# A change to a kernel

A Trainium2 kernel in raw Bass. Each change is traced through the code before it is run; then its result is given, and at the end why.

## The inputs

From the reference program:

~~~python
kernel_name = 'mk_prb_d2_jaxref_r8_d66a27'
~~~

The reference program's inputs, by name, type and shape:

~~~text
L0_attn_x: float32 [4, 1024, 128]
L0_attn_w_qkv: float32 [384, 128]
L0_attn_w_proj: float32 [128, 128]
L0_attn_b_proj: float32 [128]
L0_attn_w_dwc: float32 [128, 3]
L0_attn_b_dwc: float32 [128]
L0_ffn_W_fc: float32 [512, 128]
L0_ffn_W_proj: float32 [128, 512]
L1_attn_norm_scale: float32 [128]
L1_attn_Wq: float32 [128, 128]
L1_attn_Wk: float32 [128, 128]
L1_attn_Wv: float32 [128, 128]
L1_attn_Wo: float32 [128, 128]
L1_ffn_w_gate: float32 [352, 128]
L1_ffn_w_up: float32 [352, 128]
L1_ffn_w_down: float32 [128, 352]
~~~

## The kernel

This version passes the check below. Parts that the changes do not touch are left out, as marked.

~~~python
from contextlib import ExitStack
import numpy as np
import concourse.bass as bass
from concourse import mybir
ALU = mybir.AluOpType
ACT = mybir.ActivationFunctionType
AX_X = mybir.AxisListType.X
F32 = mybir.dt.float32
BF16 = mybir.dt.bfloat16
I32 = mybir.dt.int32
P = 128
B, T, C = 4, 1024, 128
H, D = 16, 8
TT = T // P
CT = 4
NCH = TT // CT
W = CT * P
F0 = 512
FB = F0 // P
I1 = 352
I1P = 384
IB = I1P // P
IH = I1 // 2
BLK = 16
# ... lines 25 to 27 left out
NBW = 6 * P // BLK + I1 // BLK
HG = 4
G = H // HG
NG = B * G
KA = 96
# ... lines 33 to 42 left out
ONE_PAIR = float(np.uint32(0x3F803F80).view(np.float32))
AREA = 31600
# ... lines 45 to 65 left out
def build(nc, x, wqkvT, wp0T, bp0, wdwc, bdwc, wfcT, wpfT, nscale, wq, wk, wv, wo, wgu, wd,
          ident_d, blockones_d, headsel_d, cossin_d, strip_d, out):
    ctx = ExitStack()
    with ctx:
        def sb(name, shape, dt=F32):
            return ctx.enter_context(nc.sbuf_tensor(name, shape, dt))
        def sem(name):
            return ctx.enter_context(nc.semaphore(name))
        qparts = nc.dram_tensor("qparts", [B * H, 3 * D, T], BF16, kind="Internal").ap()
        kparts = nc.dram_tensor("kparts", [B * H, 3 * D, T], BF16, kind="Internal").ap()
        w_qkv = sb("w_qkv", [P, 3 * C])
        w_p0 = sb("w_p0", [P, C])
        w_conv = sb("w_conv", [P, 3, C])
        dwc = sb("dwc", [P, 3])
        dwb = sb("dwb", [P, 1])
        dwb_wide = sb("dwb_wide", [P, P])
        bp_wide = sb("bp_wide", [P, C])
        bias0 = sb("bias0", [P, C])
        w_fc = sb("w_fc", [P, F0])
        w_pf = sb("w_pf", [P, FB, C])
        nsc = sb("nsc", [P, 1])
        w_q = sb("w_q", [P, C])
        w_k = sb("w_k", [P, C])
        w_v = sb("w_v", [P, C])
        w_o = sb("w_o", [P, C])
        ws = sb("ws", [P, 4, C])
        ws_v = sb("ws_v", [P, C])
        w_gu = sb("w_gu", [P, 6 * P])
        w_d = sb("w_d", [P, IB, C])
        ident = sb("ident", [P, P])
        identb = sb("identb", [P, P], BF16)
        bones = sb("bones", [P, P])
        hsel = sb("hsel", [P, H])
        cossin = sb("cossin", [P, 2, T])
        strip = sb("strip", [P, T])
# ... lines 101 to 106 left out
        area = sb("area", [P, AREA])
        class Layout:
            def __init__(self):
                self.at = 0
            def __call__(self, shape, dt=F32):
                n = int(np.prod(shape)) * (2 if dt == BF16 else 4) // 4
                flat = area[:, self.at:self.at + n]
                self.at += n
                assert self.at <= AREA, self.at
# ... lines 116 to 123 left out
        qst = [stacks([HG, T], BF16) for _ in range(2)]
        kst = [stacks([HG, T], BF16) for _ in range(2)]
        w1 = Layout()
        w1.at = stacks.at
# ... lines 128 to 135 left out
        ve2 = w1([TT])
        ms2 = w1([TT])
        r3 = w1([TT])
# ... lines 139 to 145 stand in the diff
        s1 = w1([CT * 2 * H])
        r1 = w1([CT * 2 * H])
        s3 = w1([CT, H])
# ... lines 149 to 151 left out
        h0 = w1([FB, W])
        drive = w1([CT, C])
        cnt = w1([CT, C])
        ksum = w1([1])
# ... lines 156 to 161 left out
        rope_at = w1.at
        rc = w1([2, W])
        rsn = w1([2, W])
        qkr_at = w1.at
        qkr = w1([NCH, 2, W])
        hm = w1([2, W])
        parts = w1([NCH, 2, 3, W], BF16)
        w0 = Layout()
# ... lines 170 to 175 stand in the diff
        vg = [w2([TT, HG, 32]) for _ in range(2)]
        mx = w2([2, CT, HG])
        mres = w2([CT, HG])
# ... lines 179 to 196 left out
        assert w2.at <= qkr_at
# ... lines 198 to 200 left out
        def blocks(flat, nb):
            return flat.rearrange("p (k e) -> p k e", k=nb)
        PA = ctx.enter_context(nc.psum_tensor("PA", [P, 4, 512], F32))
# ... lines 204 to 211 stand in the diff
        setup_act = sem("setup_act")
        x_in = sem("x_in")
        dve_chain = sem("dve_chain")
# ... lines 215 to 222 left out
        xn_ready = sem("xn_ready")
# ... lines 224 to 226 left out
        qk_taken = sem("qk_taken")
        v0_taken = sem("v0_taken")
# ... lines 229 to 279 left out
        p2_const = sem("p2_const")
# ... lines 281 to 297 left out
        gu_taken = sem("gu_taken")
        x2_ready = sem("x2_ready")
        xr_ready = sem("xr_ready")
# ... lines 301 to 307 stand in the diff
        POOL_LINKS = G_LINKS * B + 2
        STEPS = ([(0, s) for s in range(CT)] +
                 [(1, s) for z in range(CT) for s in (z, CT + z)])
# ... lines 311 to 340 left out
        def phase1_over(eng):
            eng.wait_ge(v1_ready, 1 + NCH * B)
            eng.wait_ge(v1_taken, 1 + NCH * B)
            eng.wait_ge(rope_taken, 1 + 2 * NCH * B)
            eng.wait_ge(rope_added, 1 + NCH * B)
# ... lines 346 to 353 left out
        def batches(eng, batch):
            batch(0, None)
            with eng.Fori(0, B - 1) as i:
                batch(i + 1, i)
            batch(None, B - 1)
        from_one = [drive_ready, v1_taken, xaT_ready, qT0_ready, qk_taken, v0_taken, rope_taken, cnt_ready, x1_ready,
# ... lines 360 to 363 left out
        class Chain:
            def __init__(self, eng, s):
                self.eng, self.s, self.base, self.n = eng, s, 0, 0
            def link(self, ins):
                self.n += 1
                ins.then_inc(self.s, 1)
                self.eng.wait_ge(self.s, self.base + self.n)
        @block.sync
# ... lines 372 to 382 stand in the diff
                         wgu.rearrange("(b p) k -> p b k", p=P)).then_inc(weights_in, 16)
            sp.dma_start(wblk[:, 48:NBW, :].rearrange("p k e -> p (k e)"), wd).then_inc(weights_in, 16)
            sp.dma_start(cossin[:, :, :], cossin_d).then_inc(weights_in, 16)
            sp.dma_start(bp_wide[:, :], bp0.broadcast_to([P, C])).then_inc(weights_in, 16)
            for b in range(1, B):
                sp.wait_ge(x_in, 16 * b)
                sp.dma_start(x_all[:, TT * b:TT * (b + 1), :],
                             x[b].rearrange("(n p) c -> p n c", p=P)).then_inc(x_in, 16)
            def store_parts(b):
                for c in range(NCH):
                    sp.wait_ge(parts_ready, 1 + 2 * (NCH * b + c + 1))
                    for z, scratch in ((0, qparts), (1, kparts)):
                        dst = scratch[bass.ds(b * H, H), :, c * W:(c + 1) * W]
                        for r in range(3):
                            sp.dma_start(dst[:, r * D:(r + 1) * D, :],
                                         parts[:, c, z, r, :]).then_inc(parts_out, 16)
            with sp.Fori(0, B - 1) as b:
                store_parts(b)
            def load_stack(n, par):
                for dst, src, moves in ((qst[par], qparts, ((0, 0, D), (D, 0, 2 * D), (3 * D, 0, 3 * D))),
                                        (kst[par], kparts, ((0, D, 2 * D), (2 * D, 2 * D, D), (3 * D, 0, 3 * D)))):
                    for row, part, rows in moves:
                        heads = src[bass.ds(n * HG, HG), part:part + rows, :]
                        sp.dma_start(dst[row:row + rows, :, :], heads.rearrange("h r t -> r h t")).then_inc(stage_in, 16)
            def load_m(n, par, c):
                sp.wait_ge(mT_ready, 2 * n + c + 1)
                sp.dma_start(qst[par][KA:KM, :, c * W:(c + 1) * W], mT[0:3 * HG, c, :]).then_inc(m_in, 16)
            sp.wait_ge(p2_const, 2)
            sp.wait_ge(parts_out, 1 + 96 * NCH * (B - 1))
            load_stack(0, 0)
            store_parts(B - 1)
            load_m(0, 0, 0)
            sp.wait_ge(parts_out, 1 + 96 * NCH * B)
            def sp_group(n, par, first, final):
                if not final:
                    if not first:
                        sp.wait_ge(scored, NP_ * n)
# ... lines 420 to 423 left out
            groups(sp, sp_group)
            with sp.Fori(0, NK // 2) as h:
                for z in range(2):
                    k = 2 * h + z
                    sp.wait_ge(xo_ready, 1 + k + 1)
                    sp.dma_start(out.rearrange("b (k i p) c -> p (b k) i c", p=P, i=CT)[:, bass.ds(k, 1), :, :],
# ... lines 430 to 450 stand in the diff
                last.then_inc(ready, 1)
            def turn_xn(a, c):
# ... lines 453 to 463 left out
            def qkv(a, c, z):
                r = CT // 2 * (NCH * a + c) + z
                pe.wait_ge(qk_taken, 1 + r)
                pe.wait_ge(v0_taken, 1 + r)
                for i in range(2):
                    t0 = (c * CT + 2 * z + i) * P
                    last = mm(PA[:, i, 0:3 * C], xnT[:, t0:t0 + P], w_qkv[:, :], start=True, stop=True)
# ... lines 471 to 488 left out
            def kv(a, c):
                pe.wait_ge(k5_ready, 1 + NCH * a + c + 1)
                pe.wait_ge(v0_taken, 1 + 2 * (NCH * a + c + 1))
# ... lines 492 to 506 left out
            def v1(b, c):
                for i in range(CT):
                    t0 = (c * CT + i) * P
                    last = mm(PB[:, 1, i * P:(i + 1) * P], xaT[:, t0:t0 + P], ws_v[:, :], start=True, stop=True)
                last.then_inc(v1_ready, 1)
            def pe_batch(a, b):
                if b is not None:
# ... lines 514 to 518 left out
                    pe.wait_ge(qk_taken, 1 + 2 * NCH * (b + 1))
                    pe.wait_ge(v0_taken, 1 + 2 * NCH * (b + 1))
                    for c in range(NCH):
                        for i in range(CT):
                            t0 = (c * CT + i) * P
                            last = mm(PA[:, 2 * c + i // 2, (i % 2) * 2 * P:(i % 2) * 2 * P + C + H],
# ... lines 525 to 530 left out
                    project(b, 0)
                if a is not None:
                    turn_xn(a, 0)
# ... lines 534 to 550 stand in the diff
                    pe.wait_ge(qT0_ready, 1 + NCH * a + 1)
                if b is not None:
                    turn_xa(b, 0)
# ... lines 554 to 556 left out
                    if a is not None:
                        pe.wait_ge(relu_ready, 1 + FB * NCH * (a + 1))
                        pe.wait_ge(v0_taken, 1 + 2 * NCH * (a + 1))
# ... lines 560 to 572 left out
                    kv(a, 1)
                if b is not None:
                    pe.wait_ge(rope_taken, 1 + 2 * NCH * b + 2)
# ... lines 576 to 581 stand in the diff
                tb, j = UNITS[u]
                used = {0: -1, 1: -1, 2: 0, 3: 0, 16: 14, 17: 16}.get(u, u - 3 if u < 16 else u - 1)
                if not (isinstance(n, int) and n == 0 and used <= 0):
                    pe.wait_ge(max_taken, 32 * n + used)
                w = (tb + 1) * P
                for s0 in range(0, w, 512):
                    sw = min(512, w - s0)
                    last = mm(PA[:, max_bank(u) + s0 // 512, 0:sw], qst[par][0:KA, j, tb * P:(tb + 1) * P],
                              kst[par][0:KA, j, s0:s0 + sw], start=True, stop=True)
                last.then_inc(max_scored, 1)
            def score(n, par, k, p):
# ... lines 593 to 596 left out
                for h in range(HP[k]):
                    last = mm(PB[:, (BEFORE[k] + p) % 2, h * w:(h + 1) * w],
                              kst[par][0:KM, HP[k] * p + h, s * P:(s + 1) * P],
                              qst[par][0:KM, HP[k] * p + h, c * W + off:(c + 1) * W], start=True, stop=True)
                last.then_inc(scored, 1)
            def turn_m(n, c):
                pe.wait_ge(m_split, 2 * n + c + 1)
                for i in range(CT):
                    last = tr(PD[0:3 * HG, 0:W // 2].bitcast(BF16)[:, i * P:(i + 1) * P],
                              mp[:, c, i].rearrange("p r j -> p (r j)"), identb[:, :])
# ... lines 607 to 736 left out
            with pe.Fori(0, NK // 2) as h:
                for z in range(2):
# ... lines 739 to 741 left out
                    for i in range(CT):
                        last = tr(PB[:, z, i * P:(i + 1) * P], oS[z][:, i, :],
                                  ident[:, :])
                    last.then_inc(os_turned, 1)
                for z in range(2):
# ... lines 747 to 749 left out
                    for i in range(CT):
                        last = mm(PA[:, z, i * P:(i + 1) * P], oT[z][:, i * P:(i + 1) * P], w_o[:, :],
                                  start=True, stop=True)
                    last.then_inc(down_ready, 1)
        @block.scalar
# ... lines 755 to 765 stand in the diff
                act.wait_ge(kv_ready, 1 + NCH * a)
                av(v0[:, c * CT + 2 * z:c * CT + 2 * z + 2, 0:C], PA[:, 0:2, 2 * C:3 * C], ACT.Copy).then_inc(v0_taken, 1)
            def relu_square(a, c, f):
# ... lines 769 to 771 left out
                av(h0[:, f, :], PB[:, f % 2, :], ACT.Relu).then_inc(relu_ready, 1)
                act.wait_ge(relu_ready, 1 + n + 1)
                av(h0[:, f, :], h0[:, f, :], ACT.Square).then_inc(h0_ready, 1)
            def take_y(a, c):
                act.wait_ge(y_ready, 1 + NCH * a + c + 1)
                act.wait_ge(cnt_ready, 1 + NCH * a + c)
                av(drive[:, :, :], PB[:, 0, :].rearrange("p (i c) -> p i c", i=CT), ACT.Copy).then_inc(drive_ready, 1)
            def take_xn(a, c):
                act.wait_ge(xn_turned, 1 + NCH * a + c + 1)
                av(xnT[:, c * W:(c + 1) * W], PC[:, :], ACT.Copy).then_inc(xnT_ready, 1)
            def square_qk(a, c):
                act.wait_ge(qk2_ready, NCH * a + c + 1)
                act.wait_ge(cube_ready, 1 + NCH * a + c)
                av(sq[:, :, :], qk2[:, :, :], ACT.Square).then_inc(sq_ready, 1)
            def take_q(a, c):
                act.wait_ge(q_turned, 1 + NCH * a + c + 1)
                act.wait_ge(num_ready, 1 + NCH * a)
                av(qT0[:, c * W:(c + 1) * W], PC[:, :], ACT.Copy).then_inc(qT0_ready, 1)
            def take_xa(b, c):
                act.wait_ge(xa_turned, 1 + NCH * b + c + 1)
                act.wait_ge(v1_ready, 1 + NCH * b)
                av(xaT[:, c * W:(c + 1) * W], PC[:, :], ACT.Copy).then_inc(xaT_ready, 1)
# ... lines 794 to 800 left out
            def high_parts(b, c):
# ... lines 802 to 804 left out
                av(parts[:, c, 1, 2, :], qkr[:, c, 1, :], ACT.Copy).then_inc(hi_ready, 1)
            def act_batch(a, b):
                if b is not None:
                    for c in range(NCH):
                        act.wait_ge(ao_turned, 1 + NCH * b + c + 1)
                        act.wait_ge(proj_ready, 1 + NCH * b)
                        av(aoT[:, 1 + c * W:1 + (c + 1) * W], PC[:, :], ACT.Copy).then_inc(aoT_ready, 1)
# ... lines 812 to 837 left out
                    take_q(a, 1)
                if b is not None:
# ... lines 840 to 845 stand in the diff
                act.wait_ge(m_turned, 2 * n + c + 1)
                if not (isinstance(n, int) and n == 0):
                    act.wait_ge(m_in, 16 * (2 * n + c - 1))
                av(mT[0:3 * HG, c, :], PD[0:3 * HG, 0:W // 2].bitcast(BF16), ACT.Copy).then_inc(mT_ready, 1)
            def take_o(n, c):
# ... lines 851 to 854 left out
                av(oc[:, :], PC[:, :], ACT.Copy).then_inc(oc_ready, 1)
            def take_xq(n):
                act.wait_ge(xq_turned, n + 1)
                av(xqT[:, :], PD[:, 0:FT * P], ACT.Copy).then_inc(xqT_ready, 1)
            def take_gu(n, u):
# ... lines 860 to 862 left out
                av(gub[:, :, u // 2, (u % 2) * IH:(u % 2 + 1) * IH],
                   PD[:, 0:2 * IH].rearrange("p (g e) -> p g e", g=2), ACT.Copy).then_inc(gu_taken, 1)
            take_m(0, 0)
            take_xq(0)
            def take_h(n, i, first):
# ... lines 868 to 870 left out
                av(hT[:, i, :, :], PD[:, 0:I1P].rearrange("p (m n) -> p m n", m=IB), ACT.Copy).then_inc(hT_ready, 1)
            def act_group(n, par, first, final):
# ... lines 873 to 883 left out
                def end(k):
# ... lines 885 to 888 left out
                    if k == SILU_STEP:
# ... lines 890 to 893 left out
                        av(sg[:, :, :], gub[:, 0, :, :], ACT.Silu).then_inc(silu_ready, 1)
# ... lines 895 to 898 left out
                for k, (c, s) in enumerate(STEPS):
# ... lines 900 to 902 left out
                    for p in range(PIECES[k]):
                        act.wait_ge(scored, NP_ * n + BEFORE[k] + p + 1)
                        av(probs[:, k % SLOTS, hp * p:hp * (p + 1), off:W],
# ... lines 906 to 914 left out
            with act.Fori(0, NK // 2) as h:
                for z in range(2):
                    k = 2 * h + z
                    act.wait_ge(os_turned, 1 + 2 * h)
                    av(oS[z][:, :, :], o_all[:, z * CT:(z + 1) * CT, bass.ds(G * h, G), :]
                       .rearrange("p i g e -> p i (g e)"), ACT.Copy).then_inc(os_ready, 1)
                for z in range(2):
# ... lines 922 to 924 left out
                    av(oT[z][:, :], PB[:, z, :], ACT.Copy).then_inc(oT_ready, 1)
        @block.gpsimd
# ... lines 927 to 947 stand in the diff
                pool.wait_ge(q_turned, 1 + NCH * a + c)
                tt(qk[:, :, :], sq[:, :, :], qk2[:, :, :], ALU.mult).then_inc(cube_ready, 1)
            def norm_k(a, c):
                pool.wait_ge(cube_ready, 1 + NCH * a + c + 1)
                pool.wait_ge(rk_ready, NCH * a + c + 1)
                tt(qk2[:, :, C:2 * C].rearrange("p i (h d) -> p i h d", d=D),
                   qk[:, :, C:2 * C].rearrange("p i (h d) -> p i h d", d=D),
                   rk[:, :, :].unsqueeze(3).to_broadcast([P, CT, H, D]), ALU.mult).then_inc(k5_ready, 1)
            def low_parts(b, c):
# ... lines 957 to 959 left out
                for z in range(2):
                    last = tt(parts[:, c, z, 1, :], qkr[:, c, z, :], hi[z], ALU.subtract)
                ch.link(last)
                pool.wait_ge(parts_ready, 1 + 2 * (NCH * b + c))
                for z in range(2):
                    last = tt(hm[:, z, :], parts[:, c, z, 1, :], hi[z], ALU.add)
                ch.link(last)
                for z in range(2):
                    tt(lo[z], qkr[:, c, z, :], hm[:, z, :], ALU.subtract).then_inc(parts_ready, 1)
            def pool_batch(a, b):
                if b is not None:
                    ch.base, ch.n = G_LINKS * b, 0
# ... lines 972 to 977 stand in the diff
                        last = tt(tile, tile, bias0[:, :], ALU.add)
                    last.then_inc(bias_added, 1)
# ... lines 980 to 991 left out
                if b is not None:
                    for c in range(NCH):
                        low_parts(b, c)
                    assert ch.n == G_LINKS, ch.n
# ... lines 996 to 1000 left out
            pool.wait_ge(pool_chain, G_LINKS * B + 1)
# ... lines 1002 to 1004 left out
            pool.wait_ge(pool_chain, G_LINKS * B + 2)
# ... lines 1006 to 1011 left out
            def fp4_end(y, e, dst, scale):
                nc.gpsimd.tensor_tensor(y, y, e, ALU.subtract).then_inc(pool_chain, 1)
# ... lines 1014 to 1032 left out
            def silu_up(n, first):
# ... lines 1034 to 1036 left out
                nc.gpsimd.tensor_tensor(hb[:, :, :], sg[:, :, :], gub[:, 1, :, :], ALU.mult).then_inc(hb_ready, 1)
# ... lines 1038 to 1058 left out
        def _(dve):
            v = nc.vector
            ch = Chain(dve, dve_chain)
            link = ch.link
            def fp4_start(src, nb, amax, scale, rscale, y, e, link):
                for i in range(6):
                    link(fp4_step(i, src, nb, amax, scale, rscale, y, e))
                return fp4_step(6, src, nb, amax, scale, rscale, y, e)
            def fp4_step(i, src, nb, amax, scale, rscale, y, e):
                if i == 0:
                    return v.tensor_reduce(amax, src, AX_X, ALU.max, apply_absolute_value=True)
                if i == 1:
                    return v.tensor_scalar(scale, amax, 1.0 / 6.0, 1e-12, ALU.mult, ALU.max)
                if i == 2:
                    return v.reciprocal(rscale, scale)
                if i == 3:
                    return v.scalar_tensor_tensor(y, src, SHRINK, rscale.unsqueeze(2).to_broadcast([P, nb, BLK]),
                                                  ALU.mult, ALU.mult)
                if i == 4:
                    return v.tensor_scalar(e.bitcast(I32), y.bitcast(I32), EXPONENT, None, ALU.bitwise_and)
# ... lines 1079 to 1110 stand in the diff
                v.memset(d2[:, 0:1], 0.0)
                for i in range(TT):
                    last = v.bn_stats(st[:, i, :], tile_of(b, i))
                link(last)
                v.tensor_tensor(d2[:, :], st[:, :, 1], st[:, :, 4], ALU.subtract)
                v.tensor_tensor(ms[:, :], st[:, :, 1], st[:, :, 4], ALU.add)
                link(v.tensor_tensor(ve[:, :], st[:, :, 2], st[:, :, 5], ALU.add))
                v.tensor_scalar(mean, ms[:, :], 0.5, None, ALU.mult)
                v.tensor_tensor(d2[:, :], d2[:, :], d2[:, :], ALU.mult)
                link(v.tensor_scalar(ve[:, :], ve[:, :], 1.0 / C, None, ALU.mult))
                link(v.scalar_tensor_tensor(var[:, :], d2[:, :], 0.25, ve[:, :], ALU.mult, ALU.add))
                v.tensor_scalar(ve[:, :], var[:, :], EPS_LN, None, ALU.add).then_inc(ready, 1)
            def relu_qk(a, c, z):
# ... lines 1124 to 1127 left out
                v.tensor_scalar(qk[:, 2 * z:2 * z + 2, :], PA[:, 0:2, 0:2 * C], 0.0, EPS0, ALU.max,
                                ALU.add).then_inc(qk_taken, 1)
            def norm_qk(a, c):
                q = NCH * a + c
                dve.wait_ge(qk_taken, 1 + 2 * (q + 1))
                link(v.tensor_reduce(s1[:, :], qk[:, :, :].rearrange("p i (h d) -> p (i h) d", d=D), AX_X, ALU.add))
                link(v.reciprocal(r1[:, :], s1[:, :]))
                dve.wait_ge(kv_ready, 1 + q)
                v.tensor_tensor(qk2[:, :, :].rearrange("p i (h d) -> p (i h) d", d=D),
                                qk[:, :, :].rearrange("p i (h d) -> p (i h) d", d=D),
                                r1[:, :].unsqueeze(2).to_broadcast([P, CT * 2 * H, D]),
                                ALU.mult).then_inc(qk2_ready, 1)
# ... lines 1140 to 1145 left out
            def spikes(a, c):
# ... lines 1147 to 1149 left out
                link(v.tensor_scalar(cnt[:, :, :], y, THETA[0], None, ALU.is_ge))
                for k in range(1, 4):
                    link(v.scalar_tensor_tensor(cnt[:, :, :], y, THETA[k], cnt[:, :, :], ALU.is_ge, ALU.add))
                v.scalar_tensor_tensor(cnt[:, :, :], y, THETA[4], cnt[:, :, :], ALU.is_ge,
                                       ALU.add).then_inc(cnt_ready, 1)
# ... lines 1155 to 1157 left out
                v.scalar_tensor_tensor(tiles, cnt[:, :, :], 0.2, tiles, ALU.mult, ALU.add).then_inc(spikes_added, 1)
                dve.wait_ge(spikes_added, q + 1)
            def rotate(b, c):
                q = NCH * b + c
                dve.wait_ge(rope_added, 1 + q)
                for z in range(2):
                    dve.wait_ge(qk1_ready, 2 * q + z + 1)
                    v.tensor_tensor(rc[:, z, :], PA[:, 2 * (1 - z), :], cossin[:, 0, c * W:(c + 1) * W], ALU.mult)
                    v.tensor_tensor(rsn[:, z, :], PA[:, 2 * (1 - z) + 1, :], cossin[:, 1, c * W:(c + 1) * W],
                                    ALU.mult).then_inc(rope_taken, 1)
                dve.wait_ge(rope_taken, 1 + 2 * (q + 1))
                dve.wait_ge(parts_ready, 1 + 2 * NCH * b)
                v.tensor_tensor(qkr[:, c, :, :], rc[:, :, :], rsn[:, :, :], ALU.add).then_inc(rope_added, 1)
            def add_attention(b, c):
                dve.wait_ge(proj_ready, 1 + NCH * b + c + 1)
                tiles = x_all[:, bass.ds(b * TT + c * CT, CT), :]
# ... lines 1174 to 1186 stand in the diff
                        num = PA[:, 2 * c:2 * c + 2, :].rearrange("p a (z e) -> p (a z) e", z=2)
                        link(v.reciprocal(rz[:, c, :, :], num[:, :, C:C + H]))
                        v.tensor_tensor(ao[:, c * CT:(c + 1) * CT, :].rearrange("p i (h d) -> p i h d", d=D),
                                        num[:, :, 0:C].rearrange("p i (h d) -> p i h d", d=D),
                                        rz[:, c, :, :].unsqueeze(3).to_broadcast([P, CT, H, D]),
                                        ALU.mult).then_inc(ao_ready, 1)
# ... lines 1193 to 1198 stand in the diff
                    for c in range(NCH):
                        for i in range(c * CT, (c + 1) * CT):
                            last = v.tensor_scalar(xn[:, i, :], tile_of(a, i), mean1[:, i:i + 1], rs1[:, i:i + 1],
                                                   ALU.subtract, ALU.mult)
# ... lines 1203 to 1206 left out
                    relu_qk(a, 0, 0)
                if b is not None:
                    add_attention(b, 1)
# ... lines 1210 to 1215 stand in the diff
                if a is not None:
                    norm_k2(a, 0)
                if b is not None:
                    dve.wait_ge(rs2_ready, b + 1)
                    rstd2 = rs2[:, bass.ds(b * TT, TT)]
                    link(v.tensor_tensor(ms2[:, :], rstd2, rstd2, ALU.mult))
                    link(v.tensor_tensor(ms2[:, :], ms2[:, :], var2[:, :], ALU.mult))
                    v.tensor_scalar(ms2[:, :], ms2[:, :], EPS_RMS, None, ALU.add).then_inc(ms_ready, 1)
# ... lines 1224 to 1227 left out
                if b is not None:
                    dve.wait_ge(r3_ready, b + 1)
                    link(v.tensor_tensor(rr[:, :], rs2[:, bass.ds(b * TT, TT)], r3[:, :], ALU.mult))
                    dve.wait_ge(xa_turned, 1 + NCH * b)
                    for c in range(NCH):
                        for i in range(c * CT, (c + 1) * CT):
                            last = v.tensor_scalar(xa[:, i, :], tile_of(b, i), mean2[:, bass.ds(b * TT + i, 1)],
                                                   rr[:, i:i + 1], ALU.subtract, ALU.mult)
                        last.then_inc(xa_ready, 1)
                if a is not None:
# ... lines 1238 to 1243 stand in the diff
                if a is not None:
                    dve.wait_ge(kv_ready, 1 + NCH * (a + 1))
                    dve.wait_ge(num_ready, 1 + NCH * a)
                    link(v.tensor_scalar(ksum[:, :], PD[:, C:C + 1], EPS0, None, ALU.add))
                    v.tensor_tensor(kvx[:, 0:C], PD[:, 0:C], bones[:, :], ALU.mult)
# ... lines 1249 to 1255 stand in the diff
                tb, j = UNITS[u]
                w = (tb + 1) * P
                hold(dve, max_scored, 32 * n + u + 1)
                scores = PA[:, :, :].rearrange("p a b -> p (a b)")[:, 512 * max_bank(u):512 * max_bank(u) + w]
                v.tensor_tensor_reduce(scores, scores, strip[:, T - w:T], 1.0, -3.4e38, ALU.add, ALU.max,
                                       mx[:, tb // CT, tb % CT, j:j + 1]).then_inc(max_taken, 1)
            def split_m(n, c):
# ... lines 1263 to 1267 left out
                v.tensor_scalar(mp[:, c, :, 0, :], m, -1.0, None, ALU.mult).then_inc(split_chain, 1)
                dve.wait_ge(split_chain, k + 1)
                v.scalar_tensor_tensor(mres[:, :, :], m, -1.0, mp[:, c, :, 0, :], ALU.mult, ALU.subtract).then_inc(split_chain, 1)
# ... lines 1271 to 1273 left out
                v.tensor_tensor(mp[:, c, :, 2, :], mres[:, :, :], mp[:, c, :, 1, :], ALU.subtract).then_inc(m_split, 1)
            def norm_o(n, c):
                k = 2 * n + c
                dve.wait_ge(o_turned, k + 1)
                po = PD[:, :].rearrange("p (i j e) -> p i j e", i=CT, j=HG)
                v.reciprocal(ro[:, :, :], po[:, :, :, D]).then_inc(ro_ready, 1)
                dve.wait_ge(ro_ready, k + 1)
                v.tensor_tensor(o_all[:, c * CT:(c + 1) * CT, bass.ds(n, 1), :]
                                .rearrange("p i o (j d) -> p i (o j) d", d=D), po[:, :, :, 0:D],
                                ro[:, :, :].unsqueeze(3).to_broadcast([P, CT, HG, D]), ALU.mult).then_inc(o_ready, 1)
            def fp4_x(n, i):
                at = 0 if isinstance(n, int) and n == 0 else FFN_LINKS * (n - 1) + X_STEPS
# ... lines 1286 to 1293 left out
                else:
                    dve.wait_ge(ffn_chain, at + i)
# ... lines 1296 to 1298 left out
            def fp4_h(n, i, final=False):
                at = FFN_LINKS * n + (X_STEPS if final else 2 * X_STEPS)
# ... lines 1301 to 1304 left out
                else:
                    dve.wait_ge(ffn_chain, at + i)
# ... lines 1307 to 1315 left out
            def add_ffn(n):
                dve.wait_ge(down_ready, n + 1)
                tiles = x_all[:, bass.ds(FT * n, FT), :]
                v.tensor_tensor(tiles, PD[:, 0:FT * P].rearrange("p (i c) -> p i c", i=FT), tiles,
                                ALU.add).then_inc(x2_ready, 1)
# ... lines 1321 to 1352 left out
            with dve.Fori(0, NK // 2) as h:
                for z in range(2):
# ... lines 1355 to 1357 left out
                    v.tensor_tensor(xo[z][:, :, :], PA[:, z, :].rearrange("p (i c) -> p i c", i=CT),
                                    x_all[:, bass.ds(CT * k, CT), :], ALU.add).then_inc(xo_ready, 1)
def kernel(**inputs):
# ... lines 1361 to 1367 left out
    ident = np.eye(P, dtype=f)
# ... lines 1369 to 1375 left out
    strip = np.zeros((P, T), f)
    strip[:, T - P:] = np.where(np.arange(P)[None, :] > np.arange(P)[:, None], f(NEG), f(0))
    data = [
        a["L0_attn_x"], a["L0_attn_w_qkv"].T, a["L0_attn_w_proj"].T, a["L0_attn_b_proj"][None, :],
        a["L0_attn_w_dwc"], a["L0_attn_b_dwc"][:, None], a["L0_ffn_W_fc"].T, a["L0_ffn_W_proj"].T,
        a["L1_attn_norm_scale"][:, None], a["L1_attn_Wq"], a["L1_attn_Wk"], a["L1_attn_Wv"], a["L1_attn_Wo"],
        gu, a["L1_ffn_w_down"], ident, blockones, headsel, cossin, strip,
    ]
# ... lines 1384 to 1392 left out
~~~

## The check

Each version is built for the chip and then run in the instruction-level simulator with its race detector on. The run must end, and the outputs must be finite and agree with the reference within bounds. A version can fail by a data race, a semaphore race, a deadlock, NaN or inf, wrong values, a read of memory that it has not written, or a refusal by the build. The simulator fills memory that was never written with NaN and refuses most reads of bytes that still belong to an earlier tile.

## Change 1, to the kernel above

~~~diff
--- before.py
+++ after.py
@@ -139,7 +139,6 @@
         rr = w1([TT])
         xn = w1([TT, C])
         xnT = w1([T])
-        qk_at = w1.at
         qk = w1([CT, 2 * C])
         qk2 = w1([CT, 2 * C])
         sq = w1([CT, 2 * C])
@@ -170,6 +169,8 @@
         w0.at = rope_at
         wblk = w0([NBW, BLK])
         wblkq = w0([NBW, BLK])
+        wy, we = w0([NBW, BLK]), w0([NBW, BLK])
+        wa, wsc, wr = w0([NBW]), w0([NBW]), w0([NBW])
         w2 = Layout()
         w2.at = stacks.at
         probs = w2([SLOTS, HG, W])
@@ -204,8 +205,8 @@
         PB = ctx.enter_context(nc.psum_tensor("PB", [P, 2, 512], F32))
         PC = ctx.enter_context(nc.psum_tensor("PC", [P, 512], F32))
         PD = ctx.enter_context(nc.psum_tensor("PD", [P, 512], F32))
+        first_in = sem("first_in")
         weights_in = sem("weights_in")
-        wide_in = sem("wide_in")
         setup_v = sem("setup_v")
         setup_pool = sem("setup_pool")
         setup_pe = sem("setup_pe")
@@ -301,7 +302,7 @@
         hr_ready = sem("hr_ready")
         out_done = [sem("out_done_even"), sem("out_done_odd")]
         p3_const = sem("p3_const")
-        VA_LINKS, VB_LINKS, G_LINKS = 19, 9, 4
+        SETUP_LINKS, VA_LINKS, VB_LINKS, G_LINKS = 12, 19, 9, 4
         NK = B * NCH
         X_STEPS, H_STEPS = 7, 6
         FFN_LINKS = X_STEPS + H_STEPS
@@ -372,11 +373,11 @@
         def _(sp):
             for s in from_one:
                 sp.sem_inc(s, 1)
-            loads = [(w_qkv, wqkvT), (w_p0, wp0T), (dwc, wdwc), (dwb, bdwc), (w_fc, wfcT),
-                     (nsc, nscale), (w_q, wq), (w_k, wk), (w_v, wv), (w_o, wo),
-                     (ident, ident_d), (bones, blockones_d), (hsel, headsel_d), (strip, strip_d)]
             sp.dma_start(x_all[:, 0:TT, :], x[0].rearrange("(n p) c -> p n c", p=P)).then_inc(x_in, 16)
-            for dst, src in loads:
+            for dst, src in [(ident, ident_d), (w_qkv, wqkvT), (w_fc, wfcT)]:
+                sp.dma_start(dst[:, :], src).then_inc(first_in, 16)
+            for dst, src in [(dwb, bdwc), (w_p0, wp0T), (dwc, wdwc), (nsc, nscale), (bones, blockones_d),
+                             (hsel, headsel_d), (w_q, wq), (w_k, wk), (w_v, wv), (w_o, wo), (strip, strip_d)]:
                 sp.dma_start(dst[:, :], src).then_inc(weights_in, 16)
             sp.dma_start(w_pf[:, :, :], wpfT.rearrange("(b p) c -> p b c", p=P)).then_inc(weights_in, 16)
             sp.dma_start(wblk[:, 0:48, :].rearrange("p (b k) e -> p b (k e)", b=6),
@@ -430,21 +431,26 @@
                                  xo[z][:, :, :]).then_inc(out_done[z], 16)
             for z in range(2):
                 sp.wait_ge(out_done[z], 1 + 8 * NK)
-        N_WEIGHTS = 16 * 19
+        N_FIRST, N_WEIGHTS = 16 * 3, 16 * 16
         @block.tensor
         def _(pe):
             mm = nc.tensor.matmul
             tr = nc.tensor.transpose
-            pe.wait_ge(setup_v, 1)
-            mm(PD[:, 0:C], dwb_wide[:, :], w_p0[:, :], start=True, stop=True).then_inc(setup_pe, 1)
-            pe.wait_ge(setup_v, 2)
-            for n in range(9):
-                last = tr(PA[:, n // 3, (n % 3) * P:(n % 3 + 1) * P] if n < 8 else PA[0:96, 2, 2 * P:3 * P],
-                          wblkq[:, 8 * n:min(8 * n + 8, NBW), :].rearrange("p k e -> p (k e)"), ident[:, :])
-            last.then_inc(setup_pe, 1)
-            pe.wait_ge(setup_v, 3)
-            pe.wait_ge(setup_act, 1)
+            pe.wait_ge(first_in, N_FIRST)
             pe.wait_ge(setup_pool, 1)
+            def setup_bias():
+                pe.wait_ge(setup_v, 1)
+                mm(PD[:, 0:C], dwb_wide[:, :], w_p0[:, :], start=True, stop=True).then_inc(setup_pe, 1)
+            def setup_fp4():
+                pe.wait_ge(setup_v, 3)
+                pe.wait_ge(qk_taken, 1 + 2 * NCH)
+                pe.wait_ge(v0_taken, 1 + 2 * NCH)
+                for n in range(9):
+                    last = tr(PA[:, n // 3, (n % 3) * P:(n % 3 + 1) * P] if n < 8 else PA[0:96, 2, 2 * P:3 * P],
+                              wblkq[:, 8 * n:min(8 * n + 8, NBW), :].rearrange("p k e -> p (k e)"), ident[:, :])
+                last.then_inc(setup_pe, 1)
+                pe.wait_ge(setup_act, 1)
+                pe.wait_ge(setup_v, 4)
             def turn(tile, ready):
                 for i in range(CT):
                     last = tr(PC[:, i * P:(i + 1) * P], tile(i), ident[:, :])
@@ -534,17 +540,23 @@
                     pe.wait_ge(xnT_ready, NCH * a + 1)
                     qkv(a, 0, 0)
                     spiking1(a, 0, (0, 1))
-                if b is not None:
+                if b is None:
+                    setup_bias()
+                else:
                     project(b, 1)
                 if a is not None:
                     qkv(a, 0, 1)
                     spiking1(a, 0, (2, 3))
                     turn_xn(a, 1)
+                    if b is None:
+                        pe.wait_ge(weights_in, N_WEIGHTS)
                     spiking2(a, 0)
                     pe.wait_ge(xnT_ready, NCH * a + 2)
                     turn_q(a, 0)
                     qkv(a, 1, 0)
                     spiking1(a, 1, (0, 1))
+                    if b is None:
+                        pe.wait_ge(setup_v, 2)
                     kv(a, 0)
                     qkv(a, 1, 1)
                     spiking1(a, 1, (2, 3))
@@ -576,6 +588,8 @@
                     qk1(b, 1, 1)
                     pe.wait_ge(v1_taken, 1 + NCH * b + 1)
                     v1(b, 1)
+                else:
+                    setup_fp4()
             batches(pe, pe_batch)
             phase1_over(pe)
             def score_max(n, par, u):
@@ -755,11 +769,12 @@
         def _(act):
             av = nc.scalar.activation
             ch = Chain(act, act_chain)
-            act.wait_ge(setup_pe, 2)
-            act.wait_ge(setup_pool, 1)
-            nc.scalar.activation(w_gu[:, 0:6 * P].rearrange("p (a n) -> p a n", a=2), PA[:, 0:2, 0:3 * P], ACT.Copy)
-            nc.scalar.activation(w_d[:, 0:2, :], PA[:, 2, 0:2 * P].rearrange("p (a n) -> p a n", a=2), ACT.Copy)
-            nc.scalar.activation(w_d[0:96, 2, :], PA[0:96, 2, 2 * P:3 * P], ACT.Copy).then_inc(setup_act, 1)
+            def setup_fp4():
+                act.wait_ge(setup_pe, 2)
+                act.wait_ge(setup_pool, 1)
+                av(w_gu[:, 0:6 * P].rearrange("p (a n) -> p a n", a=2), PA[:, 0:2, 0:3 * P], ACT.Copy)
+                av(w_d[:, 0:2, :], PA[:, 2, 0:2 * P].rearrange("p (a n) -> p a n", a=2), ACT.Copy)
+                av(w_d[0:96, 2, :], PA[0:96, 2, 2 * P:3 * P], ACT.Copy).then_inc(setup_act, 1)
             def take_v0(a, c, z):
                 r = 2 * (NCH * a + c) + z
                 act.wait_ge(qk_taken, 1 + r + 1)
@@ -840,6 +855,8 @@
                     take_xa(b, 1)
                     take_v1(b, 1)
                     high_parts(b, 1)
+                else:
+                    setup_fp4()
             batches(act, act_batch)
             phase1_over(act)
             def take_m(n, c):
@@ -927,21 +944,21 @@
         def _(pool):
             tt = nc.gpsimd.tensor_tensor
             ch = Chain(pool, pool_chain)
-            for st_ in (*qst, *kst):
-                last = nc.gpsimd.memset(st_[:, :, :].rearrange("p j t -> p (j t)").bitcast(F32), 0.0)
-            last.then_inc(p2_const, 1)
-            pool.wait_ge(p2_const, 1)
-            for st_ in kst:
-                last = nc.gpsimd.memset(st_[KA:P, :, :].rearrange("p j t -> p (j t)").bitcast(F32), ONE_PAIR)
-            last.then_inc(p2_const, 1)
-            pool.wait_ge(p2_const, 2)
             nc.gpsimd.memset(half[:, :], -0.5)
             nc.gpsimd.memset(v0[:, :, C:C + 1], 1.0)
             nc.gpsimd.memset(w_d[:, 2, :], 0.0)
             nc.gpsimd.memset(aoT[:, 0:1], 0.0)
             nc.gpsimd.memset(aoT[:, T + 1:T + 2], 0.0).then_inc(setup_pool, 1)
             pool.wait_ge(setup_pool, 1)
-            pool.wait_ge(setup_v, 3)
+            def setup_stacks():
+                for st_ in (*qst, *kst):
+                    last = nc.gpsimd.memset(st_[:, :, :].rearrange("p j t -> p (j t)").bitcast(F32), 0.0)
+                last.then_inc(p2_const, 1)
+                pool.wait_ge(p2_const, 1)
+                for st_ in kst:
+                    last = nc.gpsimd.memset(st_[KA:P, :, :].rearrange("p j t -> p (j t)").bitcast(F32), ONE_PAIR)
+                last.then_inc(p2_const, 1)
+                pool.wait_ge(p2_const, 2)
             ch.n = 0
             def cubes(a, c):
                 pool.wait_ge(sq_ready, NCH * a + c + 1)
@@ -972,6 +989,9 @@
                 if a is not None:
                     pool.wait_ge(var1_ready, a + 1)
                     tt(rs1[:, :], ve1[:, :], half[:, :], ALU.pow).then_inc(rs1_ready, 1)
+                    if b is None:
+                        setup_stacks()
+                        pool.wait_ge(setup_v, 2)
                     pool.wait_ge(xn_ready, NCH * (a + 1))
                     for i in range(TT):
                         tile = x_all[:, bass.ds(a * TT + i, 1), :].rearrange("p o c -> p (o c)")
@@ -1079,32 +1099,34 @@
                 if i == 5:
                     return v.tensor_scalar(e, e, 1.0, ROUND, ALU.max, ALU.mult)
                 return v.tensor_tensor(y, y, e, ALU.add)
-            dve.wait_ge(weights_in, N_WEIGHTS)
-            v.memset(dwb_wide[:, :], 0.0)
-            link(v.tensor_copy(identb[:, :], ident[:, :]))
-            v.tensor_scalar(dwb_wide[:, :], dwb_wide[:, :], dwb[:, 0:1], None, ALU.add).then_inc(setup_v, 1)
-            yw = h0.rearrange("p f w -> p (f w)")[:, 0:NBW * BLK].rearrange("p (k e) -> p k e", e=BLK)
-            ew = area[:, qk_at:qk_at + NBW * BLK].rearrange("p (k e) -> p k e", e=BLK)
-            aw, sw, rw = cnt[:, 0, 0:NBW], cnt[:, 1, 0:NBW], cnt[:, 2, 0:NBW]
-            link(fp4_start(wblk[:, :, :], NBW, aw, sw, rw, yw, ew, link))
-            link(v.tensor_tensor(yw, yw, ew, ALU.subtract))
-            v.tensor_tensor(wblkq[:, :, :], yw, sw.unsqueeze(2).to_broadcast([P, NBW, BLK]),
-                            ALU.mult).then_inc(setup_v, 1)
-            link(v.tensor_scalar(ws[:, 0, :], w_q[:, :], nsc[:, 0:1], D ** -0.5, ALU.mult, ALU.mult))
-            link(v.tensor_scalar(ws[:, 2, :], w_k[:, :], nsc[:, 0:1], None, ALU.mult))
-            for n in (0, 2):
-                src = ws[:, n, :].rearrange("p (h z d) -> p h z d", z=2, d=D // 2)
-                dst = ws[:, n + 1, :].rearrange("p (h z d) -> p h z d", z=2, d=D // 2)
-                for z in range(2):
-                    v.tensor_copy(dst[:, :, z, :], src[:, :, 1 - z, :])
-            v.tensor_scalar(ws_v[:, :], w_v[:, :], nsc[:, 0:1], None, ALU.mult)
-            for j in (0, 2):
-                v.tensor_scalar(w_conv[:, j, :], w_p0[:, :], dwc[:, j:j + 1], None, ALU.mult)
-            link(v.tensor_scalar(ksum[:, :], dwc[:, 1:2], 1.0, None, ALU.add))
-            v.tensor_scalar(w_conv[:, 1, :], w_p0[:, :], ksum[:, 0:1], None, ALU.mult)
-            dve.wait_ge(setup_pe, 1)
-            v.tensor_tensor(bias0[:, :], PD[:, 0:C], bp_wide[:, :], ALU.add).then_inc(setup_v, 1)
-            setup_links = ch.n
+            def setup_bias(step):
+                if step == 0:
+                    dve.wait_ge(weights_in, N_WEIGHTS)
+                    v.memset(dwb_wide[:, :], 0.0)
+                    link(v.tensor_copy(identb[:, :], ident[:, :]))
+                    v.tensor_scalar(dwb_wide[:, :], dwb_wide[:, :], dwb[:, 0:1], None, ALU.add).then_inc(setup_v, 1)
+                else:
+                    dve.wait_ge(setup_pe, 1)
+                    v.tensor_tensor(bias0[:, :], PD[:, 0:C], bp_wide[:, :], ALU.add).then_inc(setup_v, 1)
+            def setup_fp4():
+                link(fp4_start(wblk[:, :, :], NBW, wa[:, :], wsc[:, :], wr[:, :], wy[:, :, :], we[:, :, :], link))
+                link(v.tensor_tensor(wy[:, :, :], wy[:, :, :], we[:, :, :], ALU.subtract))
+                v.tensor_tensor(wblkq[:, :, :], wy[:, :, :], wsc[:, :].unsqueeze(2).to_broadcast([P, NBW, BLK]),
+                                ALU.mult).then_inc(setup_v, 1)
+            def setup_scaled():
+                link(v.tensor_scalar(ws[:, 0, :], w_q[:, :], nsc[:, 0:1], D ** -0.5, ALU.mult, ALU.mult))
+                link(v.tensor_scalar(ws[:, 2, :], w_k[:, :], nsc[:, 0:1], None, ALU.mult))
+                for n in (0, 2):
+                    src = ws[:, n, :].rearrange("p (h z d) -> p h z d", z=2, d=D // 2)
+                    dst = ws[:, n + 1, :].rearrange("p (h z d) -> p h z d", z=2, d=D // 2)
+                    for z in range(2):
+                        v.tensor_copy(dst[:, :, z, :], src[:, :, 1 - z, :])
+                v.tensor_scalar(ws_v[:, :], w_v[:, :], nsc[:, 0:1], None, ALU.mult)
+                for j in (0, 2):
+                    v.tensor_scalar(w_conv[:, j, :], w_p0[:, :], dwc[:, j:j + 1], None, ALU.mult)
+                link(v.tensor_scalar(ksum[:, :], dwc[:, 1:2], 1.0, None, ALU.add))
+                v.tensor_scalar(w_conv[:, 1, :], w_p0[:, :], ksum[:, 0:1], None, ALU.mult).then_inc(setup_v, 1)
+                dve.wait_ge(setup_v, 4)
             def tile_of(b, i):
                 return x_all[:, bass.ds(b * TT + i, 1), :].rearrange("p o c -> p (o c)")
             def moments(b, mean, var, ve, ready):
@@ -1174,13 +1196,9 @@
                 v.tensor_tensor(tiles, PA[:, 2 + c, :].rearrange("p (i c) -> p i c", i=CT), tiles,
                                 ALU.add).then_inc(x1_ready, 1)
             def dve_batch(a, b):
-                if a is None:
-                    ch.base = setup_links + VA_LINKS * B + VB_LINKS * (B - 1)
-                elif b is None:
-                    ch.base = setup_links
-                else:
-                    ch.base = setup_links + VA_LINKS + (VA_LINKS + VB_LINKS) * b
-                ch.n = 0
+                ch.base, ch.n = 0, 0
+                if b is not None:
+                    ch.base = SETUP_LINKS + VA_LINKS + (VA_LINKS + VB_LINKS) * b
                 if b is not None:
                     for c in range(NCH):
                         dve.wait_ge(num_ready, 1 + NCH * b + c + 1)
@@ -1193,6 +1211,8 @@
                 if a is not None:
                     dve.wait_ge(x_in, 16 * (a + 1))
                     moments(a, mean1[:, :], var1, ve1, var1_ready)
+                if b is None:
+                    setup_bias(0)
                 if a is not None:
                     dve.wait_ge(rs1_ready, a + 1)
                     dve.wait_ge(xn_turned, 1 + NCH * a)
@@ -1210,6 +1230,9 @@
                 if a is not None:
                     relu_qk(a, 0, 1)
                     norm_qk(a, 0)
+                if b is None:
+                    setup_bias(1)
+                    setup_fp4()
                 if b is not None:
                     dve.wait_ge(x1_ready, 1 + NCH * (b + 1))
                     moments(b, mean2[:, bass.ds(b * TT, TT)], var2, ve2, var2_ready)
@@ -1238,6 +1261,8 @@
                     norm_qk(a, 1)
                 if b is not None:
                     rotate(b, 0)
+                else:
+                    setup_scaled()
                 if a is not None:
                     norm_k2(a, 1)
                     spikes(a, 1)
@@ -1249,7 +1274,8 @@
                     v.tensor_scalar(kvx[:, C:C + H], hsel[:, :], ksum[:, 0:1], None, ALU.mult).then_inc(kvx_ready, 1)
                 if b is not None:
                     rotate(b, 1)
-                assert ch.n == VA_LINKS * (a is not None) + VB_LINKS * (b is not None), ch.n
+                assert ch.n == (SETUP_LINKS * (b is None) + VA_LINKS * (a is not None) +
+                                VB_LINKS * (b is not None)), ch.n
             batches(dve, dve_batch)
             phase1_over(dve)
             def row_max(n, u):
~~~

### Trace

1. Hunks in order.
- `qk_at` goes.
- `wy, we, wa, wsc, wr` are added to layout `w0`, after `wblkq`.
- Semaphore `first_in` is added and `wide_in` goes.
- `SETUP_LINKS` = 12 is added.
- SP splits its loads: x[0] on `x_in`; `ident, w_qkv, w_fc` on `first_in`; the rest on `weights_in`.
- `N_FIRST` = 48, `N_WEIGHTS` = 256. The PE prologue becomes a wait plus `setup_bias` (PD) and `setup_fp4` (PA banks 0 to 2).
- PE batch 0 gains these calls and waits on `weights_in` and `setup_v` 2.
- ACT `setup_fp4` moves to the end of batch 0.
- Pool moves the `qst`/`kst` memsets into `setup_stacks` and waits on `setup_v` 2.
- The DVE prologue splits into `setup_bias(0/1)`, `setup_fp4` and `setup_scaled`, and the chain bases change.

2. Space. NBW = 48 + 22 = 70, so a block buffer has 1120 words. `w0` now takes 4 x 1120 + 3 x 70 = 4690 words from `rope_at`. The rope buffers from that point take rc 1024, rsn 1024, qkr 2048, hm 1024 and parts 3072, which is 8192. `w0` therefore stays inside a range that `w1` already covers, above the stacks.

3. Who else uses those bytes in phase 1? rc, rsn and qkr are written by `rotate`, and hm by Pool's `low_parts` after it; both run only with b not None. The first `rotate(0, 0)` on DVE waits for `qk1_ready`, which PE raises in batch 1, after its `setup_fp4` transposes of `wblkq` in batch 0. The Trainium skill states that matmuls complete in program order, so the reads are over. DVE's own fp4 links precede it. The overlap is ordered.

4. Load counts. `first_in`: three DMAs, 48. `weights_in`: dwb, w_p0, dwc, nsc, bones, hsel, w_q, w_k, w_v, w_o, strip = 11, then w_pf, two wblk parts, cossin, bp_wide = 16 DMAs, 256. Both totals equal their constants, and each wait asks for the full total.

5. Values of `setup_v`. DVE raises it in `setup_bias(0)` to 1, in `setup_bias(1)` to 2, in `setup_fp4` to 3 and in `setup_scaled` to 4. PE waits for 1 before the PD matmul, 2 before `kv(a, 0)`, 3 before the wblkq transposes and 4 at the end; Pool waits for 2 before adding `bias0`. All increments come from one engine, in that order.

6. Can batch 0 deadlock? DVE order: moments, `setup_bias(0)`, xn, relu_qk(0,0), relu_qk(0,1), norm_qk, then `dve.wait_ge(setup_pe, 1)`. PE issues `qkv(a, 0, 0)`, spiking1, then `setup_bias`, which needs only `setup_v` 1, and next `qkv(a, 0, 1)`, which DVE's second relu_qk wants. Pool waits for `setup_v` 2 after raising `rs1_ready`, so DVE's xn is not held back. PE's `setup_fp4` needs `setup_v` 3, already given by DVE before its later waits, and `qk_taken` 5, the four takes of batch 0. ACT's `setup_fp4` needs `setup_pe` 2. Then PE waits for `setup_act` and `setup_v` 4. No cycle shows in the printed lines; parts of the Pool and ACT batches are left out.

7. Banks. PD: the bias matmul is read by DVE before `setup_v` 2, and `kv` writes PD only after that wait. PA 0 to 2: the transposes wait for qk_taken and v0_taken at 5; ACT evacuates them and PE waits for `setup_act` 1 before batch 1 writes PA. Both are closed by those waits.

8. Chain counts. Setup links: identb copy 1; fp4 6 + 1 + 1 = 8; scaled 3; total 12. For batch (1, 0) base = 12 + 19 = 31, equal to what batch 0 leaves. For (None, 3): 12 + 19 + 28 x 3 = 115 = 12 + 19 x 4 + 9 x 3. The assertion and the bases agree.

9. Pool stacks. The memsets keep their `p2_const` waits, and SP waits `p2_const` 2 before `load_stack(0, 0)`. The stacks lie below `w1`, so moving them touches no phase 1 buffer. `setup_pool` still covers half, v0, w_d and aoT, and both PE and ACT wait for it.

10. Each loaded tensor against its first reader. PE reads ident, w_qkv and w_fc after `pe.wait_ge(first_in, N_FIRST)`. w_pf is read in spiking2 after `pe.wait_ge(weights_in, N_WEIGHTS)`. w_p0 on PE comes after `setup_v` 1, which follows DVE's weights_in wait. bones, hsel, nsc, dwc and bp_wide are read on DVE after the same wait.

11. Does DVE read anything now loaded under `first_in`? Yes: `link(v.tensor_copy(identb[:, :], ident[:, :]))` in `setup_bias(0)`. The wait before it is `dve.wait_ge(weights_in, N_WEIGHTS)`. Before the change, ident was in `loads` and counted in `weights_in`; now its DMA does `.then_inc(first_in, 16)`. `first_in` is a new name, so every wait on it must stand in the diff, and the only one is PE's.

12. Is there an indirect order through PE? On DVE in batch (0, None), ahead of this copy stand `dve.wait_ge(x_in, 16 * (a + 1))` and the self links of `moments`. `xn_turned` is waited on afterwards, and at 1 + 0, which SP's initial increments appear to meet. `setup_pe` 1 is waited on later still. Nothing from PE reaches DVE before the copy.

13. Does the DMA queue give the order? ident is issued on SP before all the weights_in DMAs. The Trainium skill's DMA page says completion is not FIFO per issuing engine, and that only the full 16 means that all of a DMA's data has landed. A full `weights_in` thus does not prove that ident landed. The DMA write of `ident` and DVE's read of it are unordered.

14. Forecast. The remaining moves close on their waits. The read of ident for identb is ordered by no semaphore on any schedule, and it comes early in batch 0. The race detector should report the DMA write of ident against the DVE copy. In time order the data would probably have landed, so values alone might be right, but the check includes races.

Verdict before the run: it fails with a data race (chance of passing: 9 in 100).

### Result

The version passed the check.

## Why change 1 passed

A near version failed with a data race:

~~~text
RaceCondition: Serialization hazard (Pool instruction with Q7 core 0 writing SBUF partitions 96-111 then Pool instruction with Q7 core 6 writing SBUF partitions 96-111): the earlier instruction is Pool instruction #17 and engine Pool is only synchronized with Pool instructions through #15 when the current instruction issues; two Q7 cores both reading, or both writing, the same 16 SBUF partitions at the same time can corrupt data and hang the Pool engine (seen on trn2 hardware). Make the Pool engine wait for the earlier instruction's completion before it issues the current one.
Earlier instruction:
[cut]
~~~

From that version to this one:

~~~diff
--- before.py
+++ after.py
@@ -959,4 +959,5 @@
                     last = nc.gpsimd.memset(st_[KA:P, :, :].rearrange("p j t -> p (j t)").bitcast(F32), ONE_PAIR)
                 last.then_inc(p2_const, 1)
+                pool.wait_ge(p2_const, 2)
             ch.n = 0
             def cubes(a, c):
~~~

`setup_stacks()` now runs inside Pool batch 0. Its last memsets cover `kst` rows `st_[KA:P, :, :]`, starting at partition 96. Cores are counted from the start partition, so core 0 writes 96-111 there. In the full-height adds that follow, `tt(tile, tile, bias0[:, :], ALU.add)`, core 6 writes them. The waits on `setup_v` and `xn_ready` do not wait for those memsets. `pool.wait_ge(p2_const, 2)` at the end of `setup_stacks` does, and it is the only line the near version lacks. Its message names exactly core 0 then core 6 on 96-111. Instruction #17 is likely one of the two `ONE_PAIR` memsets, and the later one likely the first bias add. The rule comes from the message.

The other risky place is `identb` reading `ident`, whose DMA now counts on `first_in`. DVE waits only for `weights_in` at 256. Later SP loads such as `w_p0`, also 128 partitions, use the same 16 engines. The Trainium skill's DMA page says a semaphore increment lands only after every earlier write from that SDMA engine, so the full count covers `ident`. The pass agrees with this, though the checker's own reason is not printed.

On a chip. No chip run of this version is shown, and a pass in the simulator leaves that open.

The trace in hindsight. Step 13 is the false one: "A full `weights_in` thus does not prove that ident landed." It took the DMA page's caution about a later DMA on fewer engines as covering every pair. `ident` and the later `w_p0` both have 128 partitions, hence k = 16 each, on one SP queue. Each engine's strongly ordered increment for `w_p0` follows that engine's `ident` write. Counting engines per load would have shown this before the run. Steps 11 and 12 are right that DVE never waits on `first_in` and that nothing from PE covers the copy, but step 14's "ordered by no semaphore on any schedule" falls with step 13.

Step 9 said "The memsets keep their `p2_const` waits" and looked only at SP and the layout. It never set the partition-96 start beside the next full-height Pool instruction, where the real hazard is closed. The other counts hold when redone.

To carry over. When Pool memsets that start at partition 96 are moved ahead of full-partition Pool work, check that Pool itself waits for their completion. When a load moves to another semaphore, count the engines of the later same-queue loads still waited on before calling its reader unordered.
